# A change to a kernel

A Trainium2 kernel in raw Bass. Each change is traced through the code before it is run; then its result is given, and at the end why.

## The inputs

From the reference program:

~~~python
kernel_name = 'mk_xattn_ffn_d4_seqx_r8_1e4b64'
~~~

The reference program's inputs, by name, type and shape:

~~~text
x: float32 [4, 256, 256]
ctx_1024: float32 [4, 256, 128]
L0_xattn_Wq: float32 [256, 2048]
L0_xattn_Wk: float32 [128, 2048]
L0_xattn_Wv: float32 [128, 2048]
L0_xattn_Wo: float32 [2048, 256]
L0_xattn_gq: float32 [128]
L0_xattn_gk: float32 [128]
L0_ffn_w_gate: float32 [1024, 256]
L0_ffn_w_up: float32 [1024, 256]
L0_ffn_w_down: float32 [256, 1024]
L1_xattn_Wq: float32 [128, 128]
L1_xattn_bq: float32 [128]
L1_xattn_Wk: float32 [128, 128]
L1_xattn_bk: float32 [128]
L1_ffn_w_gate: float32 [1024, 256]
L1_ffn_w_up: float32 [1024, 256]
L1_ffn_w_down: float32 [256, 1024]
L2_xattn_Wq: float32 [256, 256]
L2_xattn_bq: float32 [256]
L2_xattn_Wk: float32 [128, 256]
L2_xattn_bk: float32 [256]
L2_xattn_Wv: float32 [128, 256]
L2_xattn_bv: float32 [256]
L2_xattn_Wkv_dca: float32 [128, 512]
L2_xattn_bkv_dca: float32 [512]
L2_xattn_qn_w: float32 [16]
L2_xattn_qn_b: float32 [16]
L2_xattn_kn_w: float32 [16]
L2_xattn_kn_b: float32 [16]
L2_xattn_kn_dca_w: float32 [16]
L2_xattn_kn_dca_b: float32 [16]
L2_xattn_Wo: float32 [256, 256]
L2_xattn_bo: float32 [256]
L2_ffn_lut: float32 [16]
L2_ffn_gate_idx: int32 [688, 256]
L2_ffn_up_idx: int32 [688, 256]
L2_ffn_down_idx: int32 [256, 688]
L3_xattn_in_proj_w: float32 [256, 128]
L3_xattn_conv_w: float32 [256, 1, 4]
L3_xattn_conv_b: float32 [256]
L3_xattn_x_proj_w: float32 [40, 256]
L3_xattn_dt_proj_w: float32 [256, 8]
L3_xattn_dt_proj_b: float32 [256]
L3_xattn_A_log: float32 [256, 16]
L3_xattn_D: float32 [256]
L3_ffn_SU_ug: float32 [256]
L3_ffn_SU_dp: float32 [1024]
L3_ffn_Wscale_ug: float32 [2048]
L3_ffn_Wscale_dp: float32 [256]
L3_ffn_W_up: float32 [1024, 256]
L3_ffn_W_gate: float32 [1024, 256]
L3_ffn_W_down: float32 [256, 1024]
~~~

## The kernel

This version passes the check below. Parts that the changes do not touch are left out, as marked.

~~~python
import math
from contextlib import ExitStack
import concourse.bass as bass
from concourse import mybir
F32 = mybir.dt.float32
BF16 = mybir.dt.bfloat16
FP8 = mybir.dt.float8e4
I32 = mybir.dt.int32
U32 = mybir.dt.uint32
ALU = mybir.AluOpType
ACT = mybir.ActivationFunctionType
AX = mybir.AxisListType
P = 128
B, S, DIM, CDIM = 4, 256, 256, 128
T = B * S
NT = T // P
TPH = NT // 2
HALF = T // 2
KD = DIM // P
H0, D0 = 16, 128
FF = 1024
FC = FF // P
# ... lines 23 to 28 left out
HPB = 4
VW = 2 * (HD2 + 1)
NST, DTR, TAPS = 16, 8, 4
# ... lines 32 to 34 left out
BLK = 32
# ... lines 36 to 43 left out
def build(nc, a, out):
    with ExitStack() as ctx:
        def sb(name, shape, dt=F32):
            return ctx.enter_context(nc.sbuf_tensor(name, shape, dt))
# ... lines 48 to 50 left out
        def bank(i):
            return PS[:, i, :]
        PRJ = PS[:, 0:2, :].rearrange("p a n -> p (a n)")
        S_BANK, PT_BANK, O_BANK, W_BANK, SSM_BANK = 2, 4, 5, 6, 7
        QRY0 = PS[:, 6:8, :].rearrange("p a n -> p (a n)")
        X = sb("X", [P, NT, DIM])
        xn = sb("xn", [P, TPH, DIM])
# ... lines 58 to 90 left out
        tA = carve(regA)
        w0 = [tA(KD * P + 2 * P + DIM) for _ in range(2)]
        qT = [tA(T) for _ in range(2)]
        kT = [tA(T) for _ in range(2)]
        ctxN = tA(NT, P)
        wvo = [tA(DIM) for _ in range(2)]
        spill = tA(2, 2, S, dt=BF16)
        kraw = tA(NT, P)
        sq = tA(T)
        ksq = tA(NT, P)
        p0 = [tA(2, S) for _ in range(2)]
        pT0 = [tA(2, S) for _ in range(2)]
        oT0 = [tA(S) for _ in range(2)]
# ... lines 104 to 109 stand in the diff
        rq = [sb(f"rq{i}", [P, NT]) for i in range(2)]
        nrq = [sb(f"nrq{i}", [P, NT]) for i in range(2)]
# ... lines 112 to 143 left out
        mx_am = sb("mx_am", [P, QP // BLK])
        mx_s = sb("mx_s", [P, QP // BLK])
        mx_i = sb("mx_i", [P, QP // BLK])
        wn0 = raw0.bitcast(BF16).rearrange("p (s two n) -> p s two n", two=2, n=QP)[:, :, 0, :]
        wgT0, wuT0, wdT0 = tD(KD, FF, dt=BF16), tD(KD, FF, dt=BF16), tD(FC, DIM, dt=BF16)
        tA = carve(regA)
        xv = tA(TPH, DIM)
        x8 = tA(TPH, DIM, dt=FP8)
        xq = [tA(TPH, DIM, dt=BF16) for _ in range(2)]
        xqT = [tA(KD, HALF, dt=BF16) for _ in range(2)]
        sg0 = [tA(512) for _ in range(2)]
# ... lines 155 to 168 stand in the diff
        wf_g, wf_u, wf_d = tB(KD, FF), tB(KD, FF), tB(FC, DIM)
        hT = tB(FC, HALF)
        sgf = [tB(HALF) for _ in range(2)]
# ... lines 172 to 176 left out
        tA = carve(regA)
        V2flat = tA(NT * H2 * VW + P)
# ... lines 179 to 218 left out
        tA = carve(regA)
# ... lines 220 to 230 left out
        dvc, plc, acc_ = sem("dve_chain"), sem("pool_chain"), sem("act_chain")
# ... lines 232 to 237 left out
        s_mm, nb_done, exp_done, rl_done = sem("s_mm"), sem("nb_done"), sem("exp_done"), sem("rl_done")
        t_mm, pt_evac, o_mm, o_evac, w_mm, w_add, x0_add = (
            sem(n) for n in ("t_mm", "pt_evac", "o_mm", "o_evac", "w_mm", "w_add", "x0_add"))
        ssm_mm, ssm_use, dA_done, scan_done, y_done = (
            sem(n) for n in ("ssm_mm", "ssm_use", "dA_done", "scan_done", "y_done"))
# ... lines 243 to 247 left out
        mxi_done, mxu_done, mxr_done, mxw_done, wt_tr, wt_out = (
            sem(n) for n in ("mxi_done", "mxu_done", "mxr_done", "mxw_done", "wt_tr", "wt_out"))
        sc8_done, v8_done, q8_done, deq_done, xq_tr, xqT_done, gu0_mm, silu0, h0_done, hq_tr, hqT_done, d0_mm, d0_add = (
            sem(n) for n in ("sc8_done", "v8_done", "q8_done", "deq_done", "xq_tr", "xqT_done", "gu0_mm", "silu0", "h0_done", "hq_tr",
                             "hqT_done", "d0_mm", "d0_add"))
        qk1_mm, qk1_out, e1_mm, nb1_done, exp1, rl1_done, pn1, at_tr, at_out, x1_mm, x1_add = (
            sem(n) for n in ("qk1_mm", "qk1_out", "e1_mm", "nb1_done", "exp1", "rl1_done", "pn1", "at_tr", "at_out", "x1_mm", "x1_add"))
# ... lines 255 to 290 left out
        def _(sp):
# ... lines 292 to 305 left out
            for r in range(3):
                at = DTR + r * 2 * NST
                sp.dma_start(xpT[:, :, at:at + 2 * NST], a["xpT"][:, :, DTR:]).then_inc(ld_s, 16)
# ... lines 309 to 315 left out
            sp.dma_start(ln2[:, :, :], a["ln2"].rearrange("(o n) d -> o n d", o=1).to_broadcast([P, 6, HD2])).then_inc(ld_2, 16)
            sp.dma_start(mask[:, :], a["mask"]).then_inc(ld_2, 16)
            sp.dma_start(lut[:, :], a["lut"].to_broadcast([P, LUT])).then_inc(ld_i2, 16)
            for tile, name in ((su_ug, "su_ug"), (su_dp, "su_dp"), (ws3, "ws3")):
                sp.dma_start(tile[:, :], a[name]).then_inc(ld_3, 16)
            sp.wait_ge(kT_tr, H0)
            sp.wait_ge(ss_mm, H0)
            sp.dma_start(wq1, a["wq1"]).then_inc(ld_1, 16)
            sp.dma_start(wk1, a["wk1"]).then_inc(ld_1, 16)
            sp.wait_ge(wt_out, 6)
            sp.wait_ge(y_done, 2 * NST + 1)
# ... lines 327 to 330 left out
            for tile, name, n in ((bkv2[:, 0:DIM], "bk2", DIM), (bkv2[:, DIM:], "bv2", DIM), (bdca2, "bdca2", 2 * DIM),
                                  (bq2, "bq2", DIM), (bo2, "bo2", DIM)):
                sp.dma_start(tile, a[name].to_broadcast([P, n])).then_inc(ld_2, 16)
# ... lines 334 to 345 left out
            sp.dma_start(wsd, a["wsd"].to_broadcast([P, DIM])).then_inc(ld_f3, 16)
            for tile, name in ((wf_g, "wg3"), (wf_u, "wu3")):
                sp.dma_start(tile, a[name]).then_inc(ld_f3, 16)
            for t in range(NT):
                sp.wait_ge(df_add, 2 * NT + t + 1)
                sp.dma_start(out.rearrange("(t p) d -> p t d", p=P)[:, t, :], X[:, t, :]).then_inc(stored, 16)
            sp.wait_ge(stored, 16 * NT)
        @block.gpsimd
        def _(pool):
            chain = [0]
            def link(ins, base=0):
                chain[0] += 1
                ins.then_inc(plc, 1)
                pool.wait_ge(plc, base + chain[0])
# ... lines 360 to 363 left out
            def ln_pow(n):
                pool.wait_ge(ln_mv, n + 1)
                link(pool.tensor_scalar(veps[:, :], mv[:, :, 1], LN_EPS, None, ALU.add))
                pool.tensor_tensor(rstd[:, :], veps[:, :], neghalf[:, 0:TPH], ALU.pow).then_inc(ln_rstd, 1)
# ... lines 368 to 378 left out
            def scan_sum(n, i):
                pool.wait_ge(ssm_use, n * 4 + (i + 4))
                if first_one(n):
                    pool.wait_ge(y_done, 1)
                else:
                    pool.wait_ge(y_done, n * 2 + i)
                pool.tensor_tensor(halves(y3, i), halves(y3, i), halves(prod, i), ALU.add).then_inc(y_done, 1)
# ... lines 386 to 392 stand in the diff
                pool.tensor_tensor(blocks(part), blocks(part), mx_i[:, :].unsqueeze(2).to_broadcast([P, QP // BLK, BLK]),
                                   ALU.mult).then_inc(mxu_done, 1)
            def block_values(hp):
                part = raw0[:, bass.ds(hp * QP - QP, QP)]
                to = raw0.bitcast(BF16)[:, bass.ds(hp * (2 * QP) - 2 * QP, QP)]
                pool.wait_ge(mxr_done, hp)
                pool.tensor_tensor(blocks(to), blocks(part), mx_s[:, :].unsqueeze(2).to_broadcast([P, QP // BLK, BLK]),
# ... lines 400 to 405 left out
            pool.tensor_tensor(flat(y3), flat(u3), D3[:, :].unsqueeze(2).to_broadcast([P, 2, T]), ALU.mult).then_inc(y_done, 1)
# ... lines 407 to 416 left out
            with pool.Fori(1, H0 // 2 - 1) as hp:
                for par in range(2):
# ... lines 419 to 427 left out
                    add_out(g + 3, 0)
                    (block_values if par else block_units)(hp)
            g = 4 * H0 - 11
            add_out(g, 1)
            add_out(g + 1, 2)
            scan_sum(H0 - 4, 0)
            key_scale(H0 - 1)
            add_out(g + 2, 3)
            query_scale(H0 - 1, 1)
            scan_sum(H0 - 4, 1)
            add_out(g + 3, 0)
# ... lines 439 to 455 stand in the diff
                pool.wait_ge(sc8_done, tt + 1)
                pool.tensor_tensor(blocks(h0[tt % 2]), blocks(h0[tt % 2]), wide(inv8[tt % 2]), ALU.mult).then_inc(v8_done, 1)
            def dequantize(i, dst, f8, scale):
                pool.wait_ge(q8_done, i + 1)
                pool.tensor_tensor(blocks(dst), blocks(f8), wide(scale), ALU.mult).then_inc(deq_done, 1)
            def hidden(tt):
# ... lines 462 to 475 stand in the diff
                if n == 5:
                    first_tiles = V2.rearrange("p (b two) h w -> p b two h w", two=2)[:, :, 0, :, :]
# ... lines 478 to 480 left out
                if n == 8:
                    pool.wait_ge(ld_2, 16 * 13)
                    pool.wait_ge(kv2_out, 12)
                    pool.tensor_tensor(shiftw, shift0[:, 0:H2].unsqueeze(2).to_broadcast([STK, H2, S]),
                                       shift0[:, H2:].unsqueeze(1).to_broadcast([STK, H2, S]), ALU.mult).then_inc(shift_set, 1)
# ... lines 486 to 503 left out
            for st in range(3):
# ... lines 505 to 507 left out
                for g in range(FC // (2 * step)):
                    pool.tensor_tensor(dst[:, g, 0, :, :], src[:, g, 0, :, :], src[:, g, 1, :, :], ALU.add).then_inc(bf_done, 1)
                    pool.tensor_tensor(dst[:, g, 1, :, :], src[:, g, 0, :, :], src[:, g, 1, :, :], ALU.subtract).then_inc(bf_done, 1)
                pool.wait_ge(bf_done, sum(FC // (1 << k) for k in range(st + 1)))
# ... lines 512 to 516 left out
        def _(act):
# ... lines 518 to 527 left out
            def scan_prepare(s):
# ... lines 529 to 532 left out
                elif s <= 2:
# ... lines 534 to 538 left out
                    if s == 2:
                        act.copy(sel[:, :, :], sel0.unsqueeze(2).to_broadcast([96, 2 * NST, P])).then_inc(sel_set, 1)
# ... lines 541 to 564 left out
            def key_out(h, par):
                act.wait_ge(kT_tr, h + 1)
                act.activation(kT[par][:, :], PRJ, ACT.Copy, scale=gqk[:, 0:1]).then_inc(kT_evac, 1)
# ... lines 568 to 570 left out
            def output_scaled(g, b):
                act.wait_ge(rl_done, g + 1)
# ... lines 573 to 580 stand in the diff
                if first_one(n):
                    act.wait_ge(scan_done, 1)
                else:
                    act.wait_ge(scan_done, n * 2 + c)
                act.activation(dA[:, c, :, 1:], dt3[:, c, :, 1:], ACT.Exp,
                               scale=A3[:, c, bass.ds(n, 1)]).then_inc(dA_done, 1)
            def exp_scores(g, par, b):
                act.wait_ge(nb_done, g + 1)
                if not (isinstance(g, int) and g < 4):
                    act.wait_ge(w_add, g - 3)
                i = b % 2
                for q in range(2):
                    act.activation(p0[i][:, q, :], bank(S_BANK + i)[:, q * S:(q + 1) * S], ACT.Exp,
                                   bias=nb0[:, i, q:q + 1], scale=rq[par][:, 2 * b + q:2 * b + q + 1],
                                   accum_out=ls0[:, b, q:q + 1]).then_inc(exp_done, 1)
# ... lines 596 to 611 left out
            def pair(hp, first, last):
                for par in range(2):
                    h = hp * 2 + par
                    n = hp * 2 + (par - 2)
                    more = not (last and par == 1)
                    for b in range(B):
# ... lines 618 to 625 left out
                        if b == 1 and more:
# ... lines 627 to 634 left out
                        if first and s != 3:
# ... lines 636 to 655 stand in the diff
                i, j = k // 2, k % 2
                act.wait_ge(wt_tr, k + 1)
                src = bank(j).bitcast(BF16)
                if i < 2:
                    act.copy((wgT0, wuT0)[i][:, j, :], src).then_inc(wt_out, 1)
                else:
                    act.copy(wdT0[:, 4 * j:4 * j + 4, :], src.rearrange("p (c n) -> p c n", c=4)).then_inc(wt_out, 1)
            def qk1_out_(i):
                act.wait_ge(ld_1, 16 * 4)
                act.wait_ge(qk1_mm, i + 1)
                act.activation((q1T, k1T)[i], PRJ, ACT.Identity, bias=(bq1, bk1)[i][:, 0:1]).then_inc(qk1_out, 1)
            pair(0, True, False)
            with act.Fori(1, H0 // 2 - 1) as hp:
                pair(hp, False, False)
            pair(H0 // 2 - 1, False, True)
            probs_out(4 * H0 - 1, 1)
            heads_out(4 * H0 - 2, 0)
            output_scaled(4 * H0 - 3, 1)
# ... lines 674 to 686 stand in the diff
            def hidden_out(tt):
# ... lines 688 to 693 stand in the diff
                    act.wait_ge(gu0_mm, i + 1)
# ... lines 695 to 697 left out
                if tt < B:
                    act.wait_ge(rl1_done, tt + 1)
                    for q in range(2):
                        last = act.activation(p1[tt][:, q, :], p1[tt][:, q, :], ACT.Copy, scale=ls1[:, tt, q:q + 1])
                    last.then_inc(pn1, 1)
# ... lines 703 to 709 stand in the diff
            for tt in (NT - 2, NT - 1):
# ... lines 711 to 728 left out
            def keys_step(i):
# ... lines 730 to 734 left out
                if i % 4 == 0 and b:
                    b -= 1
                    act.wait_ge(stk_r, b + 1)
                    act.copy(kparts[:, :, 1:5:3, :], ks2.unsqueeze(2).to_broadcast([P, 2 * H2, 2, HD2])).then_inc(stk_m, 1)
# ... lines 739 to 741 left out
            def stack_out(j, c):
# ... lines 743 to 745 left out
                heads = slice(HPB * c, HPB * c + HPB)
                act.copy(ksT[:, heads, b * S:(b + 1) * S] if j < B else qsT[b % 2][:, heads, :], src).then_inc(stk_out, 1)
            def gate3(hf):
                act.wait_ge(ln_xn, 13 + 2 * hf)
                act.activation(sx, xn[:, :, :], ACT.Silu).then_inc(sx_done, 1)
            def ffn(f):
                for hf in range(2):
                    if f == 2:
                        for k in range(KD):
                            act.wait_ge(xh_mm, 2 * hf + k + 1)
                            act.activation(xhT[:, k, :], bank(k), ACT.Copy, scale=1.0 / DIM ** 0.5).then_inc(xh_out, 1)
                        if hf == 0:
                            gate3(1)
                    for c in range(FCH[f]):
                        i = CB[2 * f + hf] + c
                        rows = min(P, INTER2 - c * P) if f == 1 else P
# ... lines 762 to 765 left out
                        act.activation(sgf[i % 2][0:rows, :], bank(2 + i % 2)[0:rows, :], ACT.Silu, scale=gain).then_inc(siluf, 1)
# ... lines 767 to 841 left out
        def _(dve):
            chain = [0]
            base = [0]
            def link(ins):
                chain[0] += 1
                ins.then_inc(dvc, 1)
                dve.wait_ge(dvc, base[0] + chain[0])
            def layer_norm(n):
                layer_norm_stats(n)
                layer_norm_apply(n)
# ... lines 852 to 857 stand in the diff
                    last = dve.bn_aggr(mv[:, t, :], stats[:, t, :])
                last.then_inc(ln_mv, 1)
            def layer_norm_apply(n):
                t0 = TPH * half_of(n)
# ... lines 862 to 864 left out
                for t in range(TPH):
                    last = dve.tensor_scalar(xn[:, t, :], X[:, t0 + t, :], mv[:, t, 0:1], rstd[:, t:t + 1],
# ... lines 867 to 873 left out
            def scan_prepare(s):
# ... lines 875 to 894 left out
                elif s == 6:
                    link(dve.scalar_tensor_tensor(flat(sp_s), flat(sp_s), ATANH[0], flat(sp_y), ALU.add, ALU.mult))
                    dve.scalar_tensor_tensor(flat(dt3), flat(dt3), 0.0, flat(sp_s), ALU.max, ALU.add).then_inc(dt_done, 1)
# ... lines 898 to 900 left out
                    dve.sem_inc(ssm_use, 1)
                elif s == 7:
                    dve.wait_ge(du_done, 1)
            def keys_ss(h):
                dve.wait_ge(ksq_done, h + 1)
                link(dve.tensor_reduce(kss[:, :], ksq, AX.X, ALU.add))
                dve.tensor_scalar(kss[:, :], kss[:, :], 1.0 / D0, RMS_EPS, ALU.mult, ALU.add).then_inc(kss_done, 1)
# ... lines 908 to 911 left out
            def query_ss(h, src):
                dve.wait_ge(ss_mm, h + 1)
                dve.tensor_scalar(qss[:, :], src, 1.0 / D0, RMS_EPS, ALU.mult, ALU.add).then_inc(qss_done, 1)
# ... lines 915 to 925 left out
            def probs_sum(g, b):
                dve.wait_ge(exp_done, g * 2 + 2)
                dve.reciprocal(ls0[:, b, :], ls0[:, b, :]).then_inc(rl_done, 1)
            def state_in(n, i):
                dve.wait_ge(ssm_mm, n * 4 + (i + 1))
                v = lambda x: x.rearrange("p c b l -> p c (b l)")[:, :, i * HALF:(i + 1) * HALF]
                dve.tensor_tensor(v(dBu), v(du3), bank(SSM_BANK).unsqueeze(1).to_broadcast([P, 2, HALF]),
                                  ALU.mult).then_inc(ssm_use, 1)
            def state_scan(n, c):
                dve.wait_ge(dA_done, n * 2 + (c + 1))
                dve.wait_ge(ssm_use, n * 4 + 3)
                v = lambda x: x[:, c].rearrange("p b l -> p (b l)")
                dve.tensor_tensor_scan(v(hs), v(dA), v(dBu), 0.0, ALU.mult, ALU.add).then_inc(scan_done, 1)
            def state_out(n, i):
                dve.wait_ge(ssm_mm, n * 4 + (i + 3))
                dve.wait_ge(scan_done, n * 2 + 3)
                if first_one(n):
                    dve.wait_ge(y_done, 1)
                else:
                    dve.wait_ge(y_done, n * 2 + i)
                v = lambda x: x.rearrange("p c b l -> p c (b l)")[:, :, i * HALF:(i + 1) * HALF]
                ins = dve.tensor_tensor(v(prod), v(hs), bank(SSM_BANK).unsqueeze(1).to_broadcast([P, 2, HALF]), ALU.mult)
                ins.then_inc(ssm_use, 1)
# ... lines 949 to 973 left out
            def quantize_weights(hp, s):
                part = raw0[:, bass.ds(hp * QP - QP, QP)]
# ... lines 976 to 986 left out
                elif s == 7:
                    link(dve.tensor_tensor(part, part, mx_c, ALU.add))
                    dve.tensor_tensor(part, part, mx_c, ALU.subtract).then_inc(mxr_done, 1)
            LINKS = 2 * 2 + 7
            def pair(hp, first, last):
                for par in range(2):
                    h = hp * 2 + par
                    n = hp * 2 + (par - 2)
                    more = not (last and par == 1)
                    for b in range(B):
                        s = 4 * par + b
                        g = hp * 8 + s
                        if b == 0:
                            if not first:
                                state_in(n, 0)
                            query_factor(h, par)
                        score_max(g, par, b)
                        if first and b < 3:
# ... lines 1005 to 1046 stand in the diff
            dve.wait_ge(ld_raw, 48)
            dve.sem_inc(mxw_done, 1)
            with dve.Fori(1, H0 // 2 - 1) as hp:
# ... lines 1050 to 1053 left out
            base[0] = LINKS * (H0 // 2 - 3)
            pair(H0 // 2 - 1, False, True)
            def energy_max(b):
                dve.wait_ge(e1_mm, b + 1)
# ... lines 1058 to 1073 stand in the diff
                link(dve.tensor_scalar(scale[:, :], mx_am[:, :], TINY, 16.0, ALU.max, ALU.mult))
                return dve.reciprocal(inv[:, :], scale[:, :])
            def round_values(v, f8):
                dve.tensor_scalar(f8, v, 7.5 / 64, -7.5 / 64, ALU.min, ALU.max, saturate=False).then_inc(q8_done, 1)
            def quantize_x(hf):
# ... lines 1079 to 1088 stand in the diff
                    dve.wait_ge(q8_done, QH[tt - 2] + 1)
                for nb in range(2):
                    i = 2 * tt + nb
                    dve.wait_ge(silu0, i + 1)
                    ins = dve.tensor_tensor(h0[tt % 2][:, nb * 512:(nb + 1) * 512], sg0[nb], bank(4 + nb), ALU.mult)
# ... lines 1094 to 1100 stand in the diff
                if tt >= 2:
                    dve.wait_ge(deq_done, QH[tt - 2] + 1)
# ... lines 1103 to 1123 stand in the diff
                    dve.wait_ge(d0_add, TPH)
                    layer_norm_stats(4)
# ... lines 1126 to 1128 left out
            def attend1_add(td):
                dve.wait_ge(x1_mm, td + 1)
                dve.tensor_tensor(X[:, td, :], X[:, td, :], bank(6 + td % 2)[:, 0:DIM], ALU.add).then_inc(x1_add, 1)
# ... lines 1132 to 1137 left out
            dve.wait_ge(d0_add, NT)
# ... lines 1139 to 1145 left out
            def variance(v, sq, n):
                link(dve.tensor_tensor(sq, v, v, ALU.mult))
                link(dve.tensor_reduce(m2[:, 0:n, :], sq, AX.X, ALU.add))
                dve.tensor_scalar(m2[:, 0:n, :], m2[:, 0:n, :], 1.0 / HD2, QK_EPS, ALU.mult, ALU.add).then_inc(var2, 1)
# ... lines 1150 to 1159 left out
            def queries(hf, part):
                half = slice(TPH * hf, TPH * hf + TPH)
                dst, heads = qf[:, half], rows_of(qf[:, half])
# ... lines 1163 to 1173 left out
                else:
# ... lines 1175 to 1177 left out
                    dve.tensor_tensor(heads, heads, gain(1, TPH), ALU.add).then_inc(stk_f, 1)
            def output2(b):
                dve.wait_ge(wo2_mm, b + 1)
                xt = X[:, 2 * b:2 * b + 2, :]
                link(dve.tensor_tensor(xt, xt, bo2.unsqueeze(1).to_broadcast([P, 2, DIM]), ALU.add))
                dve.tensor_tensor(xt, xt, bank(0).rearrange("p (t n) -> p t n", t=2), ALU.add).then_inc(wo2_add, 1)
# ... lines 1184 to 1248 left out
            def ffn(f):
                for hf in range(2):
                    m = 2 * f + hf
                    for c in range(FCH[f]):
                        i = CB[m] + c
                        rows = min(P, INTER2 - c * P) if f == 1 else P
# ... lines 1255 to 1400 left out
        def _(pe):
# ... lines 1402 to 1409 left out
            def scan_prepare(s, i):
                if s == 0 or s == 3:
# ... lines 1412 to 1418 left out
                    lo, rows = (0, DTR) if s == 0 else (DTR, 96)
# ... lines 1420 to 1469 left out
            def probs_transpose(g, i):
                pe.wait_ge(exp_done, g * 2 + 2)
                if not first_one(g):
                    pe.wait_ge(pt_evac, g)
                for k in range(2):
                    for q in range(2):
                        last = pe.transpose(bank(PT_BANK)[:, k * S + q * P:k * S + (q + 1) * P],
                                            p0[i][:, q, k * P:(k + 1) * P], ident[:, :])
                last.then_inc(t_mm, 1)
            def heads(g, b):
                pe.wait_ge(pt_evac, g + 1)
                if not first_one(g):
                    pe.wait_ge(o_evac, g)
                for k in range(2):
                    last = pe.matmul(bank(O_BANK)[:, 0:S], ctxN[:, 2 * b + k, :], pT0[b % 2][:, k, :],
                                     start=k == 0, stop=k == 1)
                last.then_inc(o_mm, 1)
            def output(g, par, b):
                pe.wait_ge(o_evac, g + 1)
                if not first_one(g):
                    pe.wait_ge(w_add, g)
                for q in range(2):
                    last = pe.matmul(bank(W_BANK)[:, q * DIM:(q + 1) * DIM], oT0[b % 2][:, q * P:(q + 1) * P],
                                     wvo[par], start=True, stop=True)
                last.then_inc(w_mm, 1)
            def broadcast_state(n, i):
                pe.wait_ge(ssm_use, n * 4 + (i + 1))
                col = n + (NST if i >= 2 else 0)
                pe.matmul(bank(SSM_BANK), sel[:, bass.ds(col, 1), :].rearrange("k a p -> k (a p)"),
                          bc3[:, (i % 2) * HALF:(i % 2 + 1) * HALF],
                          start=True, stop=True).then_inc(ssm_mm, 1)
# ... lines 1501 to 1518 left out
            def pair(hp, first, last):
                for par in range(2):
                    h = hp * 2 + par
                    n = hp * 2 + (par - 2)
                    more = not (last and par == 1)
                    for b in range(B):
# ... lines 1525 to 1528 left out
                        if not (first and s < 1):
                            probs_transpose(hp * 8 + (s - 1), (b + 1) % 2)
                        if first:
                            scan_prepare(s, 0)
                        elif b == 0:
                            pe.wait_ge(qss_done, h + 1)
                            broadcast_state(n, 0)
# ... lines 1536 to 1550 stand in the diff
                            if not (first and s == 0):
                                scores(g, h, par, b)
                            value_weights(par)
# ... lines 1554 to 1566 stand in the diff
                        elif b == 1:
                            project_k(h + 1, 1 - par)
                        elif b == 2:
# ... lines 1570 to 1572 left out
                            else:
                                pe.wait_ge(ssm_use, n * 4 + 5)
# ... lines 1575 to 1579 left out
            def weights_transpose(k):
                i, j = k // 2, k % 2
                if k == 0:
                    pe.wait_ge(mxw_done, H0 // 2 - 1)
                    pe.wait_ge(identb_set, 1)
# ... lines 1585 to 1590 stand in the diff
                    else:
                        c = 4 * j + o // 2
                        w = wn0[:, 2 * i + o % 2, c * P:(c + 1) * P]
                    last = pe.transpose(bank(j).bitcast(BF16)[:, o * P:(o + 1) * P], w, identb[:, :])
                last.then_inc(wt_tr, 1)
            def project1(i):
                pe.wait_ge(ld_1, 16 * 4)
# ... lines 1598 to 1604 stand in the diff
            pair(0, True, False)
            pe.wait_ge(sel_set, 1)
            with pe.Fori(1, H0 // 2 - 1) as hp:
# ... lines 1608 to 1633 stand in the diff
                                            xq[hf][:, t, k * P:(k + 1) * P], identb[:, :])
# ... lines 1635 to 1654 left out
            def hidden_transpose(tt):
                pe.wait_ge(deq_done, QH[tt] + 1)
# ... lines 1657 to 1662 left out
                for c in range(FC):
                    last = pe.transpose(bank(1).bitcast(BF16)[:, c * P:(c + 1) * P], hq[tt % 2][:, c * P:(c + 1) * P], identb[:, :])
# ... lines 1665 to 1682 stand in the diff
                if tt >= 3:
# ... lines 1684 to 1700 left out
            pe.wait_ge(d0_add, NT - 2)
# ... lines 1702 to 1774 left out
            def ffn(f, wg, wu, wd, nch):
                hid = INTER2 if f == 1 else FF
                for hf in range(2):
# ... lines 1778 to 1786 left out
                    for c in range(nch):
                        i = CB[m] + c
                        rows = min(P, hid - c * P)
# ... lines 1790 to 1829 left out
                    for t in range(TPH):
# ... lines 1831 to 1842 left out
                        for c in range(nch):
                            rows = min(P, hid - c * P)
# ... lines 1845 to 1993 left out
def _constants():
# ... lines 1995 to 2002 left out
    part, head, extra = np.meshgrid(np.arange(3), np.arange(H2), np.arange(2), indexing="ij")
# ... lines 2004 to 2021 left out
~~~

## The check

Each version is built for the chip and then run in the instruction-level simulator with its race detector on. The run must end, and the outputs must be finite and agree with the reference within bounds. A version can fail by a data race, a semaphore race, a deadlock, NaN or inf, wrong values, a read of memory that it has not written, or a refusal by the build. The simulator fills memory that was never written with NaN and refuses most reads of bytes that still belong to an earlier tile.

## Change 1, to the kernel above

~~~diff
--- before.py
+++ after.py
@@ -104,6 +104,7 @@
         QP = 3 * FF * KD // (H0 // 2 - 2)
         mx_c = tA(QP)
         xh0 = [xn[:, 2 * i:2 * i + 2, :].rearrange("p t d -> p (t d)") for i in range(2)]
+        xh0_last = [kT[0][:, i * 2 * DIM:(i + 1) * 2 * DIM] for i in range(2)]
         kss = sb("kss", [P, NT])
         rk = sb("rk", [P, NT])
         qss = sb("qss", [P, NT])
@@ -155,14 +156,17 @@
         h0 = [tA(FF) for _ in range(2)]
         h8 = [tA(FF, dt=FP8) for _ in range(2)]
         hq = [tA(FF, dt=BF16) for _ in range(2)]
-        hqT = [tA(FC, P, dt=BF16) for _ in range(2)]
+        hqT = [tA(FC, P, dt=BF16)]
         inv8, sc8 = [mx_i, sb("mx_i1", [P, BLK])], [mx_s] + [sb(f"mx_s{i}", [P, BLK]) for i in (1, 2)]
-        QX = [0, 1]
-        QH = [tt + 2 for tt in range(NT)]
+        invx, scx = [inv8[1], sb("mx_ix", [P, BLK])], [sc8[2], sb("mx_sx", [P, BLK])]
+        QX = [0, 2]
+        QH = [1] + [tt + 2 for tt in range(1, NT)]
         wq1, wk1 = tA(P), tA(P)
         q1T, k1T = tA(T), tA(T)
         p1 = [tA(2, S) for _ in range(2)] + [q1T[:, i * 2 * S:(i + 1) * 2 * S].rearrange("p (q k) -> p q k", q=2) for i in range(2)]
         AT = tA(2, B, S)
+        hqT.append(tA(FC, P, dt=BF16))
+        D0_BANK = [6, 6, 7, 6, 7, 6, 7, 6]
         bq1, bk1 = sb("bq1", [P, 1]), sb("bk1", [P, 1])
         nb1, ls1 = sb("nb1", [P, B, 2]), sb("ls1", [P, B, 2])
         tB = carve(regB)
@@ -386,7 +390,8 @@
             def add_out(g, b):
                 pool.wait_ge(w_add, g + 1)
                 xt = X[:, 2 * b:2 * b + 2, :].rearrange("p t d -> p (t d)")
-                pool.tensor_tensor(xt, xt, xh0[b % 2], ALU.add).then_inc(x0_add, 1)
+                part = (xh0_last if isinstance(g, int) and g >= 4 * H0 - 2 else xh0)[b % 2]
+                pool.tensor_tensor(xt, xt, part, ALU.add).then_inc(x0_add, 1)
             def block_units(hp):
                 part = raw0[:, bass.ds(hp * QP - QP, QP)]
                 pool.wait_ge(mxi_done, hp)
@@ -439,17 +444,13 @@
             add_out(g + 4, 1)
             add_out(g + 5, 2)
             scan_sum(H0 - 3, 0)
+            add_out(g + 6, 3)
             scan_sum(H0 - 3, 1)
-            add_out(g + 6, 3)
-            scan_sum(H0 - 2, 0)
             add_out(g + 7, 0)
-            scan_sum(H0 - 2, 1)
-            for b in range(1, 4):
-                add_out(4 * H0 - 4 + b, b)
+            add_out(4 * H0 - 3, 1)
+            add_out(4 * H0 - 2, 2)
             ln_pow(2)
-            ln_pow(3)
-            for i in range(2):
-                scan_sum(H0 - 1, i)
+            add_out(4 * H0 - 1, 3)
             wide = lambda s: s[:, :].unsqueeze(2).to_broadcast([P, BLK, BLK])
             rows = lambda v: v.rearrange("p t d -> p (t d)")
             def in_units(tt):
@@ -462,14 +463,20 @@
                 if tt >= 2:
                     pool.wait_ge(hq_tr, tt - 1)
                 dequantize(QH[tt], hq[tt % 2], h8[tt % 2], sc8[tt % 3])
-            for hf in range(2):
-                dequantize(QX[hf], rows(xq[hf]), rows(x8), sc8[2])
+            dequantize(QX[0], rows(xq[0]), rows(x8), sc8[2])
+            ln_pow(3)
+            scan_sum(H0 - 2, 0)
+            scan_sum(H0 - 2, 1)
             for tt in range(NT):
                 if tt == NT - 1:
                     ln_pow(4)
                 in_units(tt)
                 if tt:
                     hidden(tt - 1)
+                if tt == 1:
+                    dequantize(QX[1], rows(xq[1]), rows(x8), scx[1])
+                if tt in (3, 4):
+                    scan_sum(H0 - 1, tt - 3)
             hidden(NT - 1)
             for n in range(5, 10):
                 ln_pow(n)
@@ -573,8 +580,9 @@
                 act.wait_ge(w_mm, g + 1)
                 if not (isinstance(g, int) and g < 2):
                     act.wait_ge(x0_add, g - 1)
+                part = (xh0_last if isinstance(g, int) and g >= 4 * H0 - 2 else xh0)[b % 2]
                 for q in range(2):
-                    last = act.activation(xh0[b % 2][:, q * DIM:(q + 1) * DIM], bank(W_BANK)[:, q * DIM:(q + 1) * DIM], ACT.Copy,
+                    last = act.activation(part[:, q * DIM:(q + 1) * DIM], bank(W_BANK)[:, q * DIM:(q + 1) * DIM], ACT.Copy,
                                           scale=ls0[:, b, q:q + 1])
                 last.then_inc(w_add, 1)
             def decay(n, c):
@@ -636,20 +644,18 @@
                             scan_prepare(s)
                         if b == 0 and not first:
                             decay(n, 1)
-                        if not more and b:
-                            if b < 3:
-                                decay(n + b, 0)
-                                decay(n + b, 1)
-                        if not more:
-                            if b < 3:
-                                weights_out(2 * b)
-                                weights_out(2 * b + 1)
-                            else:
-                                qk1_out_(0)
-                        if b == 3 and more:
+                        if not more and b < 2:
+                            weights_out(2 * b)
+                            weights_out(2 * b + 1)
+                        if not more and b == 2:
+                            qk1_out_(0)
+                        if b == 3:
                             if not (first and par == 0):
                                 decay(0 if first else n + 1, 0)
-                            key_out(h + 1, 1 - par)
+                            if more:
+                                key_out(h + 1, 1 - par)
+                            else:
+                                qk1_out_(1)
                         if first and s == 3:
                             scan_prepare(s)
             def weights_out(k):
@@ -674,13 +680,15 @@
             heads_out(4 * H0 - 1, 1)
             output_scaled(4 * H0 - 2, 2)
             output_scaled(4 * H0 - 1, 3)
-            qk1_out_(1)
-            act.wait_ge(e1_mm, B)
+            decay(NST - 2, 1)
             for b in range(B):
                 act.wait_ge(nb1_done, b + 1)
                 for q in range(2):
                     act.activation(p1[b][:, q, :], bank(b)[:, q * S:(q + 1) * S], ACT.Exp,
                                    bias=nb1[:, b, q:q + 1], accum_out=ls1[:, b, q:q + 1]).then_inc(exp1, 1)
+            decay(NST - 1, 0)
+            weights_out(4)
+            weights_out(5)
             def x_out(hf):
                 act.wait_ge(xq_tr, hf + 1)
                 act.copy(xqT[hf].rearrange("p k t -> p (k t)"), bank(hf).bitcast(BF16)).then_inc(xqT_done, 1)
@@ -688,6 +696,7 @@
                 act.wait_ge(hq_tr, tt + 1)
                 act.copy(hqT[tt % 2].rearrange("p c t -> p (c t)"), bank(1).bitcast(BF16)).then_inc(hqT_done, 1)
             x_out(0)
+            decay(NST - 1, 1)
             for tt in range(NT):
                 for nb in range(2):
                     i = 2 * tt + nb
@@ -703,7 +712,7 @@
                 if 1 <= tt <= B:
                     act.wait_ge(at_tr, tt)
                     act.copy(AT[:, :, tt - 1, :], bank(0).rearrange("p (k q) -> p k q", k=2)).then_inc(at_out, 1)
-                if tt == 1:
+                if tt == 2:
                     x_out(1)
                 if tt >= 2:
                     hidden_out(tt - 2)
@@ -852,6 +861,8 @@
             def layer_norm_stats(n):
                 t0 = TPH * half_of(n)
                 for t in range(TPH):
+                    if n in (2, 3) and t % 2 == 0:
+                        dve.wait_ge(x0_add, 4 * (H0 - 1) + (t0 + t) // 2 + 1)
                     last = dve.bn_stats(stats[:, t, :], X[:, t0 + t, :])
                 link(last)
                 for t in range(TPH):
@@ -1005,42 +1016,26 @@
                             scan_prepare(s)
                         elif b == 0:
                             state_in(n, 1)
-                        if b == 2 and more:
+                        if b == 2:
                             if not first:
                                 state_out(n, 1)
-                            keys_ss(h + 1)
+                            if more:
+                                keys_ss(h + 1)
                         if b == 3 and more:
                             keys_norm(h + 1)
                             query_ss(h + 1, (bank(O_BANK)[:, S:S + NT] if first else bank(SSM_BANK)[:, 0:NT]))
                             if first:
                                 scan_prepare(s)
-                        if not more:
-                            if b == 1:
-                                state_out(n, 0)
-                                state_out(n, 1)
-                            elif b == 2:
-                                state_in(n + 1, 1)
-                                state_scan(n + 1, 0)
-                            elif b == 3:
-                                state_out(n + 1, 1)
+                        if b == 3 and not more:
+                            state_in(n + 1, 0)
                         if not (first and s < 1):
                             probs_sum(hp * 8 + (s - 1), (b + 3) % B)
                         if not first:
                             if b == 0:
                                 state_scan(n, 0)
-                                if not more:
-                                    state_scan(n, 1)
-                            elif b == 1 and more:
+                            elif b == 1:
                                 state_scan(n, 1)
                                 state_out(n, 0)
-                        if not more:
-                            if b == 1:
-                                state_in(n + 1, 0)
-                            elif b == 2:
-                                state_scan(n + 1, 1)
-                                state_out(n + 1, 0)
-                            elif b == 3:
-                                state_in(n + 2, 0)
                         if not first and not last:
                             quantize_weights(hp, s)
             pair(0, True, False)
@@ -1058,16 +1053,14 @@
                 dve.tensor_reduce(nb1[:, b, :], bank(b).rearrange("p (q k) -> p q k", q=2), AX.X, ALU.max,
                                   negate=True).then_inc(nb1_done, 1)
             probs_sum(4 * H0 - 1, 3)
-            state_in(NST - 1, 1)
-            dve.wait_ge(x0_add, 4 * H0 - 2)
+            state_in(NST - 2, 1)
+            state_scan(NST - 2, 0)
+            for b in range(2):
+                energy_max(b)
             layer_norm_stats(2)
-            state_scan(NST - 1, 0)
-            dve.wait_ge(x0_add, 4 * H0)
+            for b in range(2, B):
+                energy_max(b)
             layer_norm_apply(2)
-            layer_norm_stats(3)
-            state_scan(NST - 1, 1)
-            for i in range(2):
-                state_out(NST - 1, i)
             def block_scales(src, scale, inv):
                 link(dve.tensor_reduce(mx_am[:, :], blocks(src), AX.X, ALU.max, apply_absolute_value=True))
                 link(dve.tensor_scalar(mx_am[:, :].bitcast(I32), mx_am[:, :].bitcast(I32), EXPO, None, ALU.bitwise_and))
@@ -1079,10 +1072,10 @@
                 rows = lambda v: v.rearrange("p t d -> p (t d)")
                 dve.wait_ge(ln_xn, 3 + hf)
                 if hf:
-                    dve.wait_ge(deq_done, 1)
-                link(block_scales(rows(xn[:, :, :]), sc8[2], inv8[1]))
+                    dve.wait_ge(deq_done, QX[0] + 1)
+                link(block_scales(rows(xn[:, :, :]), scx[hf], invx[hf]))
                 link(dve.tensor_tensor(blocks(rows(xv)), blocks(rows(xn[:, :, :])),
-                                       inv8[1][:, :].unsqueeze(2).to_broadcast([P, BLK, BLK]), ALU.mult))
+                                       invx[hf][:, :].unsqueeze(2).to_broadcast([P, BLK, BLK]), ALU.mult))
                 round_values(rows(xv), rows(x8))
             def ffn0_gated(tt):
                 if tt >= 2:
@@ -1094,7 +1087,7 @@
                     ins.then_inc(h0_done, 1)
                 dve.wait_ge(h0_done, 2 * tt + 2)
                 if tt >= 2:
-                    dve.wait_ge(deq_done, QX[1] + 1 if tt == 2 else QH[tt - 3] + 1)
+                    dve.wait_ge(deq_done, QX[0] + 1 if tt == 2 else QH[tt - 3] + 1)
                 block_scales(h0[tt % 2], sc8[tt % 3], inv8[tt % 2]).then_inc(sc8_done, 1)
             def ffn0_round(tt):
                 dve.wait_ge(v8_done, tt + 1)
@@ -1103,21 +1096,30 @@
                 round_values(h0[tt % 2], h8[tt % 2])
             def ffn0_add(tt):
                 dve.wait_ge(d0_mm, tt + 1)
-                dve.tensor_tensor(X[:, tt, :], X[:, tt, :], bank(6 + tt % 2)[:, 0:DIM], ALU.add).then_inc(d0_add, 1)
+                dve.tensor_tensor(X[:, tt, :], X[:, tt, :], bank(D0_BANK[tt])[:, 0:DIM], ALU.add).then_inc(d0_add, 1)
             def softmax1_sums(b):
                 dve.wait_ge(exp1, 2 * b + 2)
                 dve.reciprocal(ls1[:, b, :], ls1[:, b, :]).then_inc(rl1_done, 1)
             quantize_x(0)
+            state_scan(NST - 2, 1)
+            layer_norm_stats(3)
             for b in range(B):
-                energy_max(b)
+                softmax1_sums(b)
+            for i in range(2):
+                state_out(NST - 2, i)
             layer_norm_apply(3)
-            quantize_x(1)
             for tt in range(NT):
                 ffn0_gated(tt)
                 if tt:
                     ffn0_round(tt - 1)
-                if tt < B:
-                    softmax1_sums(tt)
+                if tt < 2:
+                    state_in(NST - 1, tt)
+                if tt == 1:
+                    quantize_x(1)
+                if tt in (2, 3):
+                    state_scan(NST - 1, tt - 2)
+                if tt in (3, 4):
+                    state_out(NST - 1, tt - 3)
                 if tt >= 3:
                     ffn0_add(tt - 3)
                 if tt == 6:
@@ -1536,15 +1538,13 @@
                         elif b == 1:
                             broadcast_state(n, 2)
                         elif b == 2:
-                            broadcast_state(n, 3) if more else broadcast_state(n + 1, 1)
+                            broadcast_state(n, 3)
                         elif not more:
-                            broadcast_state(n + 1, 3)
+                            broadcast_state(n + 1, 0)
                         if not (first and s < 2):
                             if first and b == 3:
                                 pe.wait_ge(qss_done, h + 2)
                             heads(hp * 8 + (s - 2), (b + 2) % B)
-                        if b == 1 and not more:
-                            broadcast_state(n, 3)
                         if not (first and s < 3):
                             output(hp * 8 + (s - 3), par if b >= 3 else 1 - par, (b + 1) % B)
                         if b == 0:
@@ -1554,13 +1554,11 @@
                             if not first:
                                 broadcast_state(n, 1)
                         if not more:
-                            if b:
-                                broadcast_state(*((n + 1, 0), (n + 1, 2), (n + 2, 0))[b - 1])
-                            if b < 3:
+                            if b < 2:
                                 weights_transpose(2 * b)
                                 weights_transpose(2 * b + 1)
                             else:
-                                project1(0)
+                                project1(b - 2)
                         elif b == 0:
                             weights_in(h + 1, 1 - par)
                             project_q(h + 1, 1 - par, PRJ)
@@ -1585,6 +1583,8 @@
                     pe.wait_ge(wvo_done, H0)
                 if i:
                     pe.wait_ge(wt_out, k - 1)
+                if i == 2:
+                    pe.wait_ge(exp1, 2 * j + 2)
                 for o in range(FC):
                     if i < 2:
                         w = wn0[:, 2 * i + o // 4, (o % 4) * DIM + j * P:(o % 4) * DIM + (j + 1) * P]
@@ -1598,7 +1598,7 @@
                 if i:
                     pe.wait_ge(qk1_out, 1)
                 else:
-                    pe.wait_ge(wt_out, 6)
+                    pe.wait_ge(wt_out, 4)
                 for j in range(2):
                     last = pe.matmul(bank(j), (wq1, wk1)[i], ctxT[:, j * HALF:(j + 1) * HALF], start=True, stop=True)
                 last.then_inc(qk1_mm, 1)
@@ -1608,26 +1608,32 @@
                 pair(hp, False, False)
             pair(H0 // 2 - 1, False, True)
             G = 4 * H0
-            probs_transpose(G - 1, 1)
-            heads(G - 2, 2)
-            output(G - 3, 1, 1)
-            broadcast_state(NST - 1, 1)
-            project1(1)
-            heads(G - 1, 3)
-            output(G - 2, 1, 2)
-            output(G - 1, 1, 3)
-            for i in (2, 3):
-                broadcast_state(NST - 1, i)
-            pe.wait_ge(qk1_out, 2)
-            pe.wait_ge(exp_done, 2 * G)
-            for b in range(B):
+            def energies(b):
+                if b == 0:
+                    pe.wait_ge(qk1_out, 2)
+                if b >= 2:
+                    pe.wait_ge(exp_done, 2 * (G - 3 + b))
                 for q in range(2):
                     last = pe.matmul(bank(b)[:, q * S:(q + 1) * S], q1T[:, (2 * b + q) * P:(2 * b + q + 1) * P],
                                      k1T[:, b * S:(b + 1) * S], start=True, stop=True)
                 last.then_inc(e1_mm, 1)
+            broadcast_state(NST - 2, 1)
+            probs_transpose(G - 1, 1)
+            heads(G - 2, 2)
+            output(G - 3, 1, 1)
+            energies(0)
+            energies(1)
+            heads(G - 1, 3)
+            output(G - 2, 1, 2)
+            energies(2)
+            energies(3)
+            output(G - 1, 1, 3)
+            broadcast_state(NST - 2, 2)
+            weights_transpose(4)
+            weights_transpose(5)
             def x_transpose(hf):
                 pe.wait_ge(deq_done, QX[hf] + 1)
-                pe.wait_ge(exp1, 2 * hf + 2)
+                pe.wait_ge(wt_out, 5 + hf)
                 for k in range(KD):
                     for t in range(TPH):
                         last = pe.transpose(bank(hf).bitcast(BF16)[:, k * HALF + t * P:k * HALF + (t + 1) * P],
@@ -1665,18 +1671,24 @@
                 last.then_inc(hq_tr, 1)
             def ffn0_down(tt):
                 pe.wait_ge(hqT_done, tt + 1)
-                if tt >= 2:
-                    pe.wait_ge(d0_add, tt - 1)
+                if tt == 0:
+                    pe.wait_ge(w_add, G)
+                elif tt == 2:
+                    pe.wait_ge(ssm_use, 4 * NST + 1)
+                else:
+                    pe.wait_ge(d0_add, 1 if tt == 1 else tt - 1)
                 for c in range(FC):
-                    last = pe.matmul(bank(6 + tt % 2)[:, 0:DIM], hqT[tt % 2][:, c, :], wdT0[:, c, :], start=c == 0, stop=c == FC - 1)
+                    last = pe.matmul(bank(D0_BANK[tt])[:, 0:DIM], hqT[tt % 2][:, c, :], wdT0[:, c, :], start=c == 0, stop=c == FC - 1)
                 last.then_inc(d0_mm, 1)
-            pe.wait_ge(w_add, G)
-            pe.wait_ge(ssm_use, 4 * NST + 1)
             x_transpose(0)
             pe.wait_ge(exp1, 2 * B)
             for tt in range(NT):
                 ffn0_gate_up(tt)
-                if tt == 1:
+                if tt == 0:
+                    broadcast_state(NST - 2, 3)
+                elif tt < 5:
+                    broadcast_state(NST - 1, tt - 1)
+                if tt == 2:
                     x_transpose(1)
                 if 1 <= tt <= B:
                     attention1_transpose(tt - 1)
~~~

### Trace

**1. Inventory, in diff order.**
- Setup: `xh0_last` aliases `kT[0]`. `hqT[1]` moves behind `AT`. New `mx_ix` and `mx_sx`, new `QX`/`QH` and `D0_BANK`.
- Pool: the last two adds read `xh0_last`. `scan_sum` for states 14 and 15 moves later, and the second x dequantize moves behind `hidden(0)`.
- ACT: `output_scaled` target, `decay` places, `weights_out(4)`/`(5)` after the softmax, `x_out(1)` at tt 2.
- DVE: per-pair waits on `x0_add`, state steps spread out, energies split around LN 2, `quantize_x(1)` inside the FFN loop, `D0_BANK` in the add.
- PE: broadcasts spread, `project1` earlier, `energies(b)`, later weight transposes, new waits in `ffn0_down`.

**2. Region A layout, in fp32 words.** First carve: w0 0-1536, qT to 3584, kT[0] 3584-4608, kT[1] to 5632, ctxN to 6656, wvo to 7168, spill to 7680, kraw to 8704, sq to 9728, ksq to 10752, p0 to 11776, pT0 to 12800, oT0 to 13312, mx_c to 14336. Second carve, new: xv to 1024, x8 to 1280, xq to 2304, xqT to 3328, sg0 to 4352, h0 to 6400, h8 to 6912, hq to 7936, hqT[0] to 8448, wq1/wk1 to 8704, q1T to 9728, k1T to 10752, p1 to 11776, AT to 13824, hqT[1] to 14336. The end is the same as before, so this carve does not grow. The two extra `sb` tiles take 256 bytes; the total cannot be formed.

**3. Is wq1 loaded over live kraw?** The loads follow `sp.wait_ge(kT_tr, H0)` and `ss_mm`. The body of the key transpose is left out; by its name `kT_tr` covers the last use of kraw. q1T now equals sq, covered by `ss_mm`. k1T equals ksq, whose last reader `keys_ss(15)` precedes the normalisation and transpose of key 15.

**4. p1 over p0 and q1T.** p1[0] and p1[1] lie on p0. Their writer waits `nb1_done`, behind `e1_mm`, which PE issues after `probs_transpose(G - 1, 1)`; the Trainium skill's TensorE page says matmuls complete in order. p1[2] covers q1T 0-512, read by energies 0 and 1, and is written after `e1_mm` 3. p1[3] covers 512-1024 and is written after `e1_mm` 4. The dropped `act.wait_ge(e1_mm, B)` was not needed.

**5. xh0_last.** g=62 writes half 0 of kT[0] and g=63 half 1. The last reader of kT[0] is score g=59, earlier on PE than `w_mm` 63. Pool and ACT use the same test `g >= 4 * H0 - 2`. Pool adds run 59, 60, 61, 62, 63. LN 2 waits `x0_add` 61 and 62, so every add from xn is finished before `layer_norm_apply(2)` overwrites xn. LN 3 waits 63 and 64, right for tiles 4-7. sg0 overlaps xh0_last: the first silu needs `gu0_mm`, xqT and `deq_done` 1, which comes from a Pool instruction behind add 63. Each core finishes its share of the add before its share of the dequantize, and both split partitions alike.

**6. Quantize order.** DVE raises `q8_done`: x0=1, round(0)=2, x1=3, round(1)=4. Pool order is QX[0]=0, QH[0]=1, QX[1]=2, QH[1]=3, then tt+2. These match. `sc8[2]` is rewritten at tt 2 after `deq_done` 1; `sc8[0]` at tt 3 after 2; `sc8[1]` at tt 4 after 4. x1 has its own scale tiles, and x8 is rewritten only after `deq_done` 1.

**7. State steps.** Head 15 has n=13. PE: 13/0, 13/1, 13/2, 13/3, 14/0; tail 14/1, 14/2; loop 14/3, 15/0, 15/1, 15/2, 15/3. DVE in 13/0, 13/1, scans, outs, in 14/0, in 14/1, outs 14, then 15. Each broadcast waits `n*4+i+1`, and `ssm_use` rises one by one to 65. ACT decays run 13/1, 14/0, 14/1, 15/0, 15/1; 15/1 waits `scan_done` 31 from `state_scan(14, 1)`, which DVE issues right after `quantize_x(0)`. `y_done` 28 and 29 for outs 14 come from sums 13; 30 and 31 for outs 15 come from sums 14, which Pool issues before the FFN loop.

**8. Does a cycle form?** `state_out(14, 1)` needs `ssm_mm` 60, so broadcast 14/3 after `ffn0_gate_up(0)`. That needs `xqT_done` 1 and `exp1` 8, neither behind the out. DVE in 15/0 waits for PE trip 1, whose gate_up needs the gated product of trip 0, issued before. In 15/1 waits for trip 2, then comes `quantize_x(1)`, then `x_transpose(1)` later in the same PE trip. ACT takes `x_out(1)` at tt 2 after `at_tr` 2. No cycle in the printed lines.

**9. Banks 0-3.** `project1(0)` waits `wt_out` 4, `project1(1)` waits `qk1_out` 1, energies 0 wait `qk1_out` 2. Energies 2 and 3 wait `exp_done` 2(G-1) and 2G, the last exps of banks 2 and 3. Weight transposes 4 and 5 wait `exp1` 2 and 4. `x_transpose` waits `wt_out` 5 and 6. At tt 2 bank 1 is shared by `x_transpose(1)` and `hidden_transpose(0)`; the latter's bank wait is left out.

**10. Banks 6 and 7.** `D0_BANK` is 6,6,7,6,7,6,7,6. Down 0 waits `w_add` G; down 1 waits `d0_add` 1; down 2 waits `ssm_use` 65, the last SSM read of bank 7; down 3 waits 2, down 4 waits 3, down 7 waits 6. Each previous user is evacuated. DVE indexes the same list.

**11. After the FFN.** `attend1_add` reads `bank(6 + td % 2)`, so td 0 takes bank 6. Its previous user used to be tile 4; it is now tile 5, and bank 7 holds tile 4. The printed wait is `pe.wait_ge(d0_add, NT - 2)`, which covers tiles 0 to 5. The waits of the x1 matmul itself are left out. If td 0 waits only for 5, tile 5's read would race; a wait for `NT - 2` would close it. The printed lines do not decide this.

**12. Weighing.** Steps 2 to 10 close on printed lines. The riskiest shown access is xh0_last under sg0 and kT[0], closed by Pool order before `deq_done` and by `w_mm`. The open doubt is the swapped parity at the end of `D0_BANK`, which would be a PSUM data race. The forecast is a pass, with that race as the main alternative.

Verdict before the run: it passes the check (chance of passing: 63 in 100).

### Result

The version passed the check. It also gave the right result on a Trainium2 chip.

## Why change 1 passed

A near version failed with a data race:

~~~text
RaceCondition: Single-core race (core 0)
WRITE(mx_i1) without proper synchronization with prior op READ(mx_i1) which is Pool instruction #160, but this WRITE is only synchronized with Pool instructions through #159.
Prior Instruction I-365 :  PL TensorTensor wait:S[sc8_done]>=2 out=[dt.float32@regA_set+5376:[[14336, 128], [1, 1024]]] in=[dt.float32@regA_set+5376:[[14336, 128], [1, 1024]], dt.float32@mx_i1_set:[[32, 128], [1, 32], [0, 32]]] op=AluOpType.mult  update:S[v8_done]++1
Current Instruction I-2471 : DVE Reciprocal wait:S[dve_chain]>=113 out=[dt.float32@mx_i1_set:[[32, 128], [1, 32]]] in=[dt.float32@mx_s2_set:[[32, 128], [1, 32]]]  update:S[dve_chain]++1
~~~

From that version to this one:

~~~diff
--- before.py
+++ after.py
@@ -159,4 +159,5 @@
         hqT = [tA(FC, P, dt=BF16)]
         inv8, sc8 = [mx_i, sb("mx_i1", [P, BLK])], [mx_s] + [sb(f"mx_s{i}", [P, BLK]) for i in (1, 2)]
+        invx, scx = [inv8[1], sb("mx_ix", [P, BLK])], [sc8[2], sb("mx_sx", [P, BLK])]
         QX = [0, 2]
         QH = [1] + [tt + 2 for tt in range(1, NT)]
@@ -474,5 +475,5 @@
                     hidden(tt - 1)
                 if tt == 1:
-                    dequantize(QX[1], rows(xq[1]), rows(x8), sc8[2])
+                    dequantize(QX[1], rows(xq[1]), rows(x8), scx[1])
                 if tt in (3, 4):
                     scan_sum(H0 - 1, tt - 3)
@@ -1073,7 +1074,7 @@
                 if hf:
                     dve.wait_ge(deq_done, QX[0] + 1)
-                link(block_scales(rows(xn[:, :, :]), sc8[2], inv8[1]))
+                link(block_scales(rows(xn[:, :, :]), scx[hf], invx[hf]))
                 link(dve.tensor_tensor(blocks(rows(xv)), blocks(rows(xn[:, :, :])),
-                                       inv8[1][:, :].unsqueeze(2).to_broadcast([P, BLK, BLK]), ALU.mult))
+                                       invx[hf][:, :].unsqueeze(2).to_broadcast([P, BLK, BLK]), ALU.mult))
                 round_values(rows(xv), rows(x8))
             def ffn0_gated(tt):
@@ -1087,7 +1088,5 @@
                 dve.wait_ge(h0_done, 2 * tt + 2)
                 if tt >= 2:
-                    dve.wait_ge(deq_done, QX[1] + 1 if tt == 2 else QH[tt - 3] + 1)
-                if tt == 1:
-                    dve.wait_ge(deq_done, QX[0] + 1)
+                    dve.wait_ge(deq_done, QX[0] + 1 if tt == 2 else QH[tt - 3] + 1)
                 block_scales(h0[tt % 2], sc8[tt % 3], inv8[tt % 2]).then_inc(sc8_done, 1)
             def ffn0_round(tt):
~~~

The place most easily broken is `quantize_x(1)`, now at `tt == 1` inside DVE's FFN loop. Just before it, `ffn0_gated(1)` hands `inv8[1]`, the tile `mx_i1`, to Pool with `sc8_done` 2. Pool's `in_units(1)` reads it and raises `v8_done` to 2. At that point DVE has waited only for `v8_done` 1, in `ffn0_round(0)`.

The near version's `block_scales(rows(xn[:, :, :]), sc8[2], inv8[1])` overwrote that tile. Its message shows this pair: the Pool TensorTensor waiting `sc8_done` >= 2 reads `mx_i1`, and a DVE Reciprocal from `mx_s2` writes it. Here `invx[1]` is `mx_ix`, so no such pair exists. The next write of `mx_i1`, at tt 3, follows `ffn0_round(1)` and its `v8_done` 2.

`scx[1]`, `mx_sx`, likewise separates x1's scale from `sc8[2]`, so at tt 2 a wait for `deq_done` 1 is enough. The tt 1 wait could go: x0's inverse is read only by DVE itself, behind a `link`. In the kernel before the change, `quantize_x(1)` ran ahead of the loop, before any `in_units` read. The deciding rule, that a write must be ordered after another engine's read, comes from the message.

The trace in hindsight. The forecast was right, but the deciding risk was only half closed. Step 6 recounts correctly (`q8_done` x0=1, round(0)=2, x1=3, round(1)=4) and says "x1 has its own scale tiles". It never sets the inverse `mx_i1` against the read in `in_units(1)`. Step 12 names `xh0_last` as the riskiest access instead.

Step 12 is false in "Steps 2 to 10 close on printed lines": step 3 rests on a left-out key transpose "by its name", and step 9 leaves a bank wait left out. The pass settles step 11's doubt about bank 6, and step 9's about bank 1, for the checker; the chip run gave the right result.

To carry over. When a producer step moves inside a loop that reuses its scratch tiles, list every tile it writes, inverses as well as scales, and find the wait that orders each write after the other engine's latest read.
